# A change to a kernel

A Trainium2 kernel in raw Bass. Each change is traced through the code before it is run; then its result is given, and at the end why.

## The inputs

From the reference program:

~~~python
kernel_name = 'mk_early_fusion_d1_tok_img1024_r4_a8685e'
~~~

The reference program's inputs, by name, type and shape:

~~~text
x: float32 [8, 256, 64, 2]
txt: float32 [8, 512, 256]
L0_tok_log_dt: float32 [256]
L0_tok_inv_A_real: float32 [256, 64]
L0_tok_A_imag: float32 [256, 64]
L0_tok_B_ri: float32 [256, 64, 2]
L0_attn_Wq: float32 [256, 1024]
L0_attn_Wk: float32 [256, 256]
L0_attn_Wv: float32 [256, 256]
L0_attn_Wo: float32 [1024, 256]
L0_ffn_Wr: float32 [256, 8]
L0_ffn_br: float32 [8]
L0_ffn_W1: float32 [8, 256, 512]
L0_ffn_b1: float32 [8, 512]
L0_ffn_W2: float32 [8, 512, 256]
L0_ffn_b2: float32 [8, 256]
~~~

## The kernel

This version passes the check below. Parts that the changes do not touch are left out, as marked.

~~~python
import math
from contextlib import ExitStack
import numpy as np
import concourse.bass as bass
from concourse import mybir
P = 128
NB, SEQ, D = 8, 768, 256
IMG, TXT = 256, 512
NS = 64
HEADS, KV, DH = 16, 4, 64
GH = HEADS // KV
TT = SEQ // P
IT = IMG // P
KC = D // P
TOK = NB * SEQ
NE, FF, TOPK = 8, 512, 2
FC = FF // P
EPS = 1e-5
LOADED = (5 * KC + 3) * 16
NIT = NB * KV
# ... lines 21 to 26 stand in the diff
U32 = mybir.dt.uint32
ALU = mybir.AluOpType
ACT = mybir.ActivationFunctionType
AX = mybir.AxisListType
def hold(eng, sem, value):
    eng.wait_ge(sem, value)
    eng.nop(nofuse=True)
class Tally:
    def __init__(self, eng, sem, base=0):
        self.eng, self.sem, self.base, self.n = eng, sem, base, 0
    def mark(self, ins):
        self.n += 1
        ins.then_inc(self.sem, 1)
        return self.n
    def link(self, ins):
        self.eng.wait_ge(self.sem, self.base + self.mark(ins))
def vandermonde(nc, sem, io, ident, img_d, wq, wk, wv, wo, wr, br, loaded):
    AN, BN = 4, 64
    GM = NB * AN
    HH = IMG // P
# ... lines 47 to 50 left out
    with ExitStack() as ctx:
        def sb(name, shape, dt=F32):
            return ctx.enter_context(nc.sbuf_tensor(name, shape, dt))
# ... lines 54 to 57 left out
        ex = [sb(f"ex{n}", [P, HH]) for n in range(6)]
# ... lines 59 to 61 left out
        b2 = sb("b2", [P, HH, NS, 2])
# ... lines 63 to 78 left out
        stored = sem("v_stored")
        id_ready, known, sq_ready = sem("v_id_ready"), sem("v_known"), sem("v_sq_ready")
        with nc.Block() as block:
            @block.sync
            def _(sp):
                sp.dma_start(logdt[:], io["log_dt"].rearrange("(a p) -> p a", p=P), allow_slow_non_contiguous=True).then_inc(loaded_a, 16)
                sp.dma_start(inva[:], io["inv_A_real"].rearrange("(a p) n -> p a n", p=P)).then_inc(loaded_a, 16)
                sp.dma_start(aim[:], io["A_imag"].rearrange("(a p) n -> p a n", p=P)).then_inc(loaded_a, 16)
                sp.dma_start(bri[:], io["B_ri"].rearrange("(a p) n r -> p a n r", p=P)).then_inc(loaded_a, 16)
                for c in range(NB):
                    sp.dma_start(cnat[:, c], io["x"][c].rearrange("(a p) n r -> p a n r", p=P)).then_inc(loaded_c, 16)
                for c in range(KC):
                    rows = slice(P * c, P * c + P)
                    sp.dma_start(wv[:, c], io["Wv"][rows]).then_inc(loaded, 16)
                    for h in range(2):
                        half = slice(DH // 2 * h, DH // 2 * (h + 1))
                        for w, name in ((wk, "Wk"), (wq, "Wq")):
                            sp.dma_start(w[:, c, h].rearrange("p (x d) -> p x d", d=DH // 2),
                                         io[name][rows].rearrange("p (x d) -> p x d", d=DH)[:, :, half]).then_inc(loaded, 16)
                sp.dma_start(wo[:], io["Wo"].rearrange("(k p) n -> p k n", p=P)).then_inc(loaded, 16)
                sp.dma_start(wr[:], io["Wr"].rearrange("(k p) n -> p k n", p=P)).then_inc(loaded, 16)
                sp.dma_start(br[:], io["br"].unsqueeze(0).to_broadcast([P, NE])).then_inc(loaded, 16)
                out = img_d.rearrange("c (q j) (a b) -> j a c q b", j=4, a=AN)
                for hh in range(HH):
                    sp.wait_ge(bank_out, 4 * (hh + 1))
                    for j in range(4):
                        for a in range(AN):
                            row = AN * NB * j + NB * a
                            sp.dma_start(out[j, a][:, hh * 32:hh * 32 + 32, :], kt[row:row + NB, hh * 32:hh * 32 + 32, :]).then_inc(stored, 16)
                sp.wait_ge(stored, 16 * HH * 4 * AN)
                sp.wait_ge(loaded, LOADED)
            @block.gpsimd
            def _(pool):
                pool.memset(ident[:], 0.0).then_inc(id_ready, 1)
                pool.wait_ge(id_ready, 1)
                pool.affine_select(out=ident[:], in_=ident[:], compare_op=ALU.not_equal, fill=1.0, base=0,
                                   pattern=[[-1, P]], channel_multiplier=1).then_inc(id_ready, 1)
            @block.scalar
            def _(act):
                act.wait_ge(loaded_a, 64)
                act.activation(nat[0][:], inva[:].rearrange("p a n -> p (a n)"), ACT.Exp).then_inc(exp_done, 1)
                for stage, k in enumerate(SQUARE):
                    act.wait_ge(known, stage + 1)
                    b = slice(k // 2 + 1, k + 1)
                    act.activation(square(0, k // 2), wre[:, :, b], ACT.Square)
                    act.activation(square(1, k // 2), wim[:, :, b], ACT.Square).then_inc(sq_ready, 1)
                for q in range(4):
                    act.wait_ge(tr_c, q + 1)
                    act.activation(ct[:].rearrange("p r h c -> p c r h")[:, 2 * q:2 * q + 2],
                                   ps[:, 1 + q].rearrange("p (c r h) -> p c r h", c=2, r=2), ACT.Copy).then_inc(ct_ready, 1)
                for q in range(8):
                    act.wait_ge(bank_full, q + 1)
                    act.activation(kt[:, 8 * q:8 * q + 8, :], ps[:, q].rearrange("p (q b) -> p q b", b=BN), ACT.Copy).then_inc(bank_out, 1)
            @block.tensor
            def _(pe):
# ... lines 134 to 160 left out
            def _(v):
# ... lines 162 to 231 left out
                for q in range(4):
                    heads = slice(P // 4 * q, P // 4 * (q + 1))
                    shape = [P, P // 4, AN, NB]
                    t1, t2, t3, t4 = (tm[k][:, 0:AN * NB * P // 4].rearrange("p (h a c) -> p h a c", a=AN, c=NB) for k in range(4))
                    cr, ci = (ct[:, k, heads].unsqueeze(2).to_broadcast(shape) for k in range(2))
                    br, bi = (b[:, heads].unsqueeze(3).to_broadcast(shape) for b in (bare, baim))
# ... lines 238 to 244 left out
def attention(nc, sem, io, ident, img_d, oT_d, wq, wk, wv, loaded):
# ... lines 246 to 251 left out
    RING = 4
    HL = 2 * DH
    HH = DH // 2
    TURN = [(0, 0), (0, 1), (1, 0), (1, 1)]
    Q_USES = [(1 + 2 * n, "q", c, h) for n, (c, h) in enumerate(TURN)]
# ... lines 257 to 259 left out
    USES = [Q_USES, Q_USES + N_USES, Q_USES + K_USES, Q_USES + V_USES]
# ... lines 261 to 263 left out
    PAIRS = [("q", 0), ("q", 1)]
    ROTS = [PAIRS, PAIRS, PAIRS + [("k", 0), ("k", 1)], PAIRS]
# ... lines 266 to 271 left out
    Q_MOVES, K_MOVES = 4 * GH, 8
    with ExitStack() as ctx:
        def sb(name, shape, dt=F32):
            return ctx.enter_context(nc.sbuf_tensor(name, shape, dt))
        table = sb("a_table", [P, 2, 2, SEQ])
        x, st, mv = sb("a_x", [P, TT, D]), sb("a_st", [P, TT, 6]), sb("a_mv", [P, TT, 2])
# ... lines 278 to 292 left out
        X = ctx.enter_context(nc.psum_tensor("ps_x", [P, 512], F32))[:]
        table_in, xnow_in, x_in, norm_dve = sem("a_table_in"), sem("a_xnow_in"), sem("a_x_in"), sem("a_norm_dve")
# ... lines 295 to 299 left out
        def wait(eng, s, value):
            if not isinstance(value, int) or value > 0:
                eng.wait_ge(s, value)
        def loop(eng, iteration, drain):
            for g in range(KV):
                iteration(0, g)
            with eng.Fori(1, NB - 1) as b:
                for g in range(KV):
                    iteration(b, g)
            for g in range(KV):
                iteration(NB - 1, g)
            if drain:
                drain()
# ... lines 313 to 319 left out
        def uses(b, g):
            if last_batch(b) and g == KV - 1:
                return []
            rows = USES[g][:len(Q_USES)] if last_batch(b) else USES[g]
            return [(use_no(b, g, n), s, job, c, h, rot_no(b, g, n // 2), n // 2 + sum(len(u) for u in ROTS[:g])) for n, (s, job, c, h) in enumerate(rows)]
        def rots(b, g):
            if last_batch(b) and g == KV - 1:
                return []
            rows = PAIRS if last_batch(b) else ROTS[g]
# ... lines 329 to 333 left out
        def where(s):
            s %= STEPS
            return (s // GRP) % 2, (s % GRP) // 2, s % 2, s // GRP // 2
        with nc.Block() as block:
            @block.sync
            def _(sp):
# ... lines 340 to 378 left out
            def _(pe):
# ... lines 380 to 433 left out
                def iteration(b, g):
                    i, par = b * KV + g, g % 2
                    now = {s: rest for rest in uses(b, g) for s in (rest[1],)}
                    for s in range(STEPS):
                        scores(b, g, s)
                        if s in now:
                            n, _, job, c, h, _, _ = now[s]
# ... lines 441 to 458 left out
            def _(act):
# ... lines 460 to 508 left out
                def iteration(b, g):
                    i = b * KV + g
                    now = {s: rest for rest in uses(b, g) for s in (rest[1],)}
                    for s in range(STEPS):
# ... lines 513 to 515 left out
                        if s in now:
                            n, _, job, c, h, rot, at = now[s]
# ... lines 518 to 531 left out
            def _(pool):
                with pool.Fori(0, NIT * STEPS // RING) as k:
                    for s in range(RING):
                        hold(pool, inv_ready, k * RING + s + 1)
                        pool.tensor_scalar(prob[:, s, :], prob[:, s, :], inv[:, s:s + 1], 1.0, ALU.mult, ALU.mult).then_inc(norm_ready, 1)
            @block.vector
            def _(v):
# ... lines 539 to 568 left out
                def norm(n, part):
# ... lines 570 to 578 left out
                    elif part == 2:
# ... lines 580 to 582 left out
                        v.wait_ge(norm_dve, k.base + k.n)
# ... lines 584 to 598 left out
                def copy_v(n, par, g):
                    wait(v, pv_done, (n - 1) * NG)
                    v.tensor_copy(val[:, par], vraw[:, :, DH * g:DH * g + DH]).then_inc(v_ready, 1)
                def maxima(i, s):
                    v.wait_ge(scores_ready, i * STEPS + s + 1)
                    v.tensor_reduce(nmax[:, s % RING:s % RING + 1], S[:, s % 2, :, 0:HALF], AX.XY, ALU.max, negate=True).then_inc(max_ready, 1)
                def invert(i, s):
                    v.wait_ge(exp_ready, i * STEPS + s + 1)
                    v.reciprocal(inv[:, s % RING:s % RING + 1], rsum[:, s % RING:s % RING + 1]).then_inc(inv_ready, 1)
                def iteration(b, g):
                    i, par = b * KV + g, g % 2
                    moved = {"q": (q_in[par], (b * 2 + (g // 2 + 1)) * (Q_MOVES * 16)), "k": (k_in[1], (b * 2 + 2) * (K_MOVES * 16))}
# ... lines 611 to 623 left out
                for part in range(6):
                    norm(0, part)
                v.wait_ge(table_in, 16)
                for rot, (job, c) in enumerate(FIRST_ROTS):
                    for part in range(5):
                        rotate(rot, rot, job, c, part, len(N_USES) + 2 * rot + 2, None)
# ... lines 630 to 636 stand in the diff
            return ctx.enter_context(nc.sbuf_tensor(name, shape, dt))
        below, ones = sb("r_below", [P, P]), sb("r_ones", [P, P])
        eight = sb("r_eight", [P, NE])
# ... lines 640 to 646 stand in the diff
        hot = sb("r_hot", [P, TOPK, TT, NE])
        mask, off, slot = sb("r_mask", [P, TT, NE]), sb("r_off", [P, TT, NE]), sb("r_slot", [P, TT, NE])
        pick = sb("r_pick", [P, TOPK, TT, NE])
# ... lines 650 to 656 stand in the diff
        L = ctx.enter_context(nc.psum_tensor("ps_rl", [P, 512], F32))
        C = ctx.enter_context(nc.psum_tensor("ps_rc", [P, 2, TT, NE], F32))
        const = sem("r_const")
        h_in = [sem(f"r_h_in{q}") for q in range(2)]
        oT_in = [sem(f"r_oT_in{q}") for q in range(3)]
        oT_free, h1_ready, var_ready, sd_ready, xn_ready = (sem(f"r_{n}") for n in ("oT_free", "h1_ready", "var_ready", "sd_ready", "xn_ready"))
        rstd_ready, run_ready, xn_free = sem("r_rstd_ready"), sem("r_run_ready"), sem("r_xn_free")
# ... lines 664 to 673 stand in the diff
                iteration(k * 2 + 1, 1)
                iteration(k * 2 + 2, 0)
            iteration(NB - 1, 1)
            drain()
        first = lambda b: isinstance(b, int) and b == 0
        with nc.Block() as block:
            @block.sync
            def _(sp):
                oT_b = oT_d.rearrange("(b g) p h s -> b p g h s", g=KV)
                sp.nop().then_inc(oT_free, 3)
                def load(b):
                    for t in range(TT):
                        sp.wait_ge(oT_free, b * TT + t + 1)
                        for g in range(KV):
                            sp.dma_start(oT[:, t % 3, g], oT_b[b][:, g, :, P * t:P * t + P]).then_inc(oT_in[t % 3], 16)
                assert NE == NB
                with sp.Fori(0, NB) as b:
                    load(b)
                    sp.dma_start(w1[:, b], io["W1"][b].rearrange("(c p) f -> p c f", p=P)).then_inc(weights_in, 16)
                    sp.dma_start(b1[:, b], io["b1"][b].unsqueeze(0).to_broadcast([P, FF])).then_inc(weights_in, 16)
                    sp.dma_start(w2[:, b], io["W2"][b].rearrange("(c p) f -> p c f", p=P)).then_inc(weights_in, 16)
                    sp.dma_start(b2[:, b], io["b2"][b].unsqueeze(0).to_broadcast([P, D])).then_inc(weights_in, 16)
                sp.wait_ge(weights_in, 4 * NE * 16)
# ... lines 697 to 704 stand in the diff
            def _(pool):
                pool.memset(ones[:], 1.0).then_inc(const, 1)
                pool.wait_ge(const, 1)
                pool.affine_select(out=below[:], in_=ones[:], compare_op=ALU.is_gt, fill=0.0, base=0,
                                   pattern=[[1, P]], channel_multiplier=-1).then_inc(const, 1)
# ... lines 710 to 716 stand in the diff
                        hold(pool, idx_ready, k * 2 + q + 2)
                        for t in range(TT):
                            for e in range(TOPK):
                                pool.indirect_dma_start(out=xs_d, out_offset=bass.IndirectOffsetOnAxis(ap=idx[:, q, e, t:t + 1], axis=0),
                                                        in_=xn[:, q, t, :], in_offset=None).then_inc(scattered[q], 16)
                        pool.wait_ge(scattered[q], k * (TT * TOPK * 16) + TT * TOPK * 16)
                        pool.nop().then_inc(xn_free, 1)
            @block.tensor
            def _(pe):
                def project(b, t):
                    pe.wait_ge(oT_in[t % 3], b * (TT // 3 * KV * 16) + (t // 3 + 1) * KV * 16)
                    pe.wait_ge(h1_ready, b * TT + t + 1)
# ... lines 729 to 745 left out
                def counts(b):
                    pe.wait_ge(mask_ready, b + 2)
                    pe.wait_ge(idx_ready, b + 1)
                    m = mask[:].rearrange("p t e -> p (t e)")
                    pe.matmul(C[:, 0].rearrange("p t e -> p (t e)"), below[:], m, start=True, stop=True)
                    pe.matmul(C[:, 1].rearrange("p t e -> p (t e)"), ones[:], m, start=True, stop=True).then_inc(count_done, 1)
# ... lines 752 to 758 left out
                    if not first(b):
                        counts(b - 1)
                def drain():
                    turn(NB - 1, 1)
                    logits(NB - 1)
                    counts(NB - 1)
                pe.wait_ge(const, 4)
                loop(iteration, drain, pe)
            @block.scalar
            def _(act):
                def root(b):
                    act.wait_ge(var_ready, b + 1)
                    act.activation(sd[:], ve[:], ACT.Sqrt).then_inc(sd_ready, 1)
                def turned(b):
                    for n in range(3):
                        act.wait_ge(tr_done, b * 3 + n + 1)
                        act.activation(xT[:].rearrange("p c s -> p (c s)")[:, 512 * n:512 * n + 512], XT[:, n], ACT.Copy).then_inc(xT_ready, 1)
# ... lines 776 to 781 stand in the diff
                def iteration(b, q):
                    if not first(b):
                        turned(b - 1)
                        if not isinstance(b, int):
# ... lines 786 to 791 stand in the diff
                    turned(NB - 1)
                    exp_gap(NB - 1)
                loop(iteration, drain, act)
            @block.vector
            def _(v):
                def add(b, q, t):
                    if t == 0:
                        v.wait_ge(h_in[q], (b >> 1) * 32 + 32)
                    if t < TT:
                        v.wait_ge(oT_free, b * TT + t + 4)
                        v.tensor_tensor(h1[:, b, t, :], A[:, t % 3, 0:D], h1[:, b, t, :], ALU.add).then_inc(h1_ready, 1)
                    if t > 0:
                        hold(v, h1_ready, b * TT + t + 3)
                        v.bn_stats(st[:, t - 1, :], h1[:, b, t - 1, :]).then_inc(norm_dve, 1)
                def norm(b, q):
# ... lines 807 to 811 left out
                    v.wait_ge(norm_dve, k.base + k.n)
                    v.tensor_scalar(ve[:], mv[:, :, 1], EPS, None, ALU.add).then_inc(var_ready, 1)
# ... lines 814 to 817 left out
                    k.link(v.tensor_scalar(y2[:], y2[:], -0.5, 1.5, ALU.mult, ALU.add))
                    assert k.n == NORM
                    v.tensor_tensor(rstd[:], y[:], y2[:], ALU.mult).then_inc(rstd_ready, 1)
# ... lines 821 to 827 stand in the diff
                    v.wait_ge(lg_done, b + 1)
                    k.mark(v.tensor_tensor(lg[:], L[:, 0:TT * NE].rearrange("p (t e) -> p t e", e=NE), br[:].unsqueeze(1).to_broadcast([P, TT, NE]), ALU.add))
                    hold(v, pick_dve, k.base + k.n)
                    for t in range(TT):
                        k.mark(v.max(m8[:, t, :], lg[:, t, :]))
                    hold(v, pick_dve, k.base + k.n)
                    for t in range(TT):
                        k.mark(v.max_index(i8[:, t, :], m8[:, t, :], lg[:, t, :]))
                    v.wait_ge(pick_dve, k.base + k.n)
                    k.link(v.tensor_copy(top[:], i8[:, :, 0:TOPK]))
                    for e in range(TOPK):
                        k.mark(v.tensor_tensor(hot[:, e], eight[:].unsqueeze(1).to_broadcast([P, TT, NE]),
                                               top[:, :, e:e + 1].to_broadcast([P, TT, NE]), ALU.is_equal))
                    v.wait_ge(pick_dve, k.base + k.n)
                    assert k.n == PICK
                    v.tensor_tensor(mask[:], hot[:, 0], hot[:, 1], ALU.add).then_inc(mask_ready, 1)
                    v.tensor_tensor(dl[:], m8[:, :, 1], m8[:, :, 0], ALU.subtract).then_inc(gap_ready, 1)
                def place(b, q):
                    k = Tally(v, place_dve, b * PLACE)
# ... lines 847 to 854 stand in the diff
                        out = off[:, t + 1, :] if t < TT - 1 else run[:]
                        k.link(v.tensor_tensor(out, off[:, t, :], C[:, 1, t, :], ALU.add))
                    k.link(v.tensor_tensor(slot[:], off[:], C[:, 0], ALU.add))
                    for e in range(TOPK):
                        k.mark(v.tensor_tensor(pick[:, e], hot[:, e], slot[:], ALU.mult))
# ... lines 860 to 866 stand in the diff
                    for t in range(TT + 1):
                        add(b, q, t)
                        if not first(b) and t == LOGITS_AT:
                            choose(b - 1)
                    norm(b, q)
                    if not first(b):
                        place(b - 1, 1 - q)
# ... lines 874 to 888 stand in the diff
    jr, e, start, ind = (sb(f"t_{x}", [P, NT]) for x in ("jr", "e", "start", "ind"))
    k = Tally(v, dve)
    link, mark = k.link, k.mark
    mark(v.tensor_copy(tail_i[:], run[:]))
    mark(v.memset(e[:], 0.0))
    mark(v.memset(start[:], 0.0))
    link(v.tensor_tensor(n[:], run[:], base[:], ALU.subtract))
# ... lines 896 to 902 stand in the diff
    link(v.tensor_scalar(last[:], end[:, NE - 1:NE], -1.0, None, ALU.add))
    link(v.tensor_scalar(jr[:], j[:], last[:], None, ALU.min))
    for x in range(NE - 1):
        link(v.tensor_scalar(ind[:], jr[:], end[:, x:x + 1], None, ALU.is_ge))
        mark(v.tensor_tensor(e[:], e[:], ind[:], ALU.add))
        link(v.scalar_tensor_tensor(out=start[:], in0=ind[:], scalar=cnt[:, x:x + 1], in1=start[:], op0=ALU.mult, op1=ALU.add))
# ... lines 909 to 922 stand in the diff
        HT = ctx.enter_context(nc.psum_tensor("ps_et", [P, 2, 512], F32))
        Y = ctx.enter_context(nc.psum_tensor("ps_ey", [P, 2, 512], F32))
# ... lines 925 to 941 stand in the diff
            for n in range(RING):
                tile(NT - RING + n, n)
        def more(j, ahead):
            return not (isinstance(j, int) and j + ahead >= NT)
        def at(table, j):
            return table[0:1, bass.ds(j, 1)]
        with nc.Block() as block:
            @block.sync
            def _(sp):
                def load(j, n):
                    row = sp.value_load(at(src_i, j), min_val=0, max_val=SLOTS - P)
                    sp.dma_start(x[:, n, :], xs_d[bass.ds(row, P), :]).then_inc(x_in[n], 16)
                for n in range(RING):
# ... lines 955 to 961 stand in the diff
            def _(pe):
                def turn_x(j, n):
                    q = n % 2
                    pe.wait_ge(x_in[n], (j >> 2) * 16 + 16)
                    wait(pe, xT_ready, j - 1)
                    for c in range(KC):
                        last = pe.transpose(X[:, q, P * c:P * c + P], x[:, n, P * c:P * c + P], ident[:])
                    last.then_inc(xt_done, 1)
                def up(j, q, ex):
                    pe.wait_ge(xT_ready, j + 1)
                    wait(pe, h_ready, j - 1)
# ... lines 973 to 975 left out
                def turn_h(j, q):
                    pe.wait_ge(h_ready, j + 1)
                    wait(pe, hT_ready, j - 1)
# ... lines 979 to 981 left out
                def down(j, q, ex):
                    pe.wait_ge(hT_ready, j + 1)
                    wait(pe, y_ready, j - 1)
# ... lines 985 to 989 left out
                def tile(j, n):
                    q = n % 2
                    if more(j, 1):
                        turn_x(j + 1, (n + 1) % RING)
                    up(j, q, expert(j))
                    if not (isinstance(j, int) and j == 0):
                        down(j - 1, 1 - q, expert(j - 1))
                    turn_h(j, q)
# ... lines 998 to 1001 left out
            def _(act):
                def copy_x(j, q):
                    act.wait_ge(xt_done, j + 1)
                    wait(act, h_done, j - 1)
                    act.activation(xT[:, q, :], X[:, q, 0:D], ACT.Copy).then_inc(xT_ready, 1)
                def relu_h(j, q):
# ... lines 1008 to 1029 stand in the diff
                    ex = v.value_load(at(exp_i, j), min_val=0, max_val=NE - 1)
                    v.wait_ge(h_done, j + 1)
                    wait(v, ht_done, j - 1)
                    v.tensor_tensor(h[:, q, :], H[:, q, :], b1[:, bass.ds(ex, 1), :].rearrange("p o f -> p (o f)"), ALU.add).then_inc(h_ready, 1)
                def bias_y(j, n):
# ... lines 1035 to 1121 stand in the diff
        def sem(name):
            return ctx.enter_context(nc.semaphore(name))
        ident = sb("ident", [P, P])
        wo, wr, br = sb("wo", [P, KV * 2, D]), sb("wr", [P, KC, NE]), sb("br", [P, NE])
        with ExitStack() as held:
            def early(name, shape):
                return held.enter_context(nc.sbuf_tensor(name, shape, F32))
            wq, wk, wv = early("wq", [P, KC, 2, HEADS * DH // 2]), early("wk", [P, KC, 2, KV * DH // 2]), early("wv", [P, KC, KV * DH])
            loaded = sem("loaded")
# ... lines 1131 to 1148 stand in the diff
    angle = inv_freq[:, None] * np.arange(SEQ, dtype=f)[None, :]
    both = np.tile(np.stack([np.cos(angle), np.sin(angle)], 1), (P // (DH // 2), 1, 1))
    return np.ascontiguousarray(np.stack([both * f(DH ** -0.5), both], 1).astype(f))
_INS = ["x", "txt", "L0_tok_log_dt", "L0_tok_inv_A_real", "L0_tok_A_imag", "L0_tok_B_ri",
# ... lines 1153 to 1169 left out
~~~

## The check

Each version is built for the chip and then run in the instruction-level simulator with its race detector on. The run must end, and the outputs must be finite and agree with the reference within bounds. A version can fail by a data race, a semaphore race, a deadlock, NaN or inf, wrong values, a read of memory that it has not written, or a refusal by the build. The simulator fills memory that was never written with NaN and refuses most reads of bytes that still belong to an earlier tile. The race detector takes semaphore waits and drains, with what follows from them, as order. Queue order serves between TensorE's matmuls and transposes, except in the row-tile case below; on another engine it does not order a compute instruction's write after an earlier compute instruction's read, whatever the distance. It also counts as data races, when nothing orders them, two engines on one PSUM bank and 32-partition quadrant, reads included; two matmuls from different row tiles of one tiling mode into one bank and quadrant; and two Pool instructions in which different Q7 cores both read or both write the same 16 partitions, the cores being counted from each operand's start partition. A wait on an engine's compute instruction covers its earlier compute instructions. Most reads of SBUF or PSUM bytes last written under another tensor's name are refused, padding included.

## Change 1, to the kernel above

~~~diff
--- before.py
+++ after.py
@@ -21,6 +21,7 @@
 STRIDE = TOK + P
 SLOTS = NE * STRIDE
 NT = TOK * TOPK // P + NE
+DX = D + 8
 F32 = mybir.dt.float32
 F32R = mybir.dt.float32r
 I32 = mybir.dt.int32
@@ -630,7 +631,7 @@
                 v.wait_ge(x_out, len(FIRST))
                 copy_v(0, 0, 0)
                 loop(v, iteration, lambda: invert(NIT - 1, STEPS - 1))
-def route(nc, sem, io, ident, img_d, oT_d, xs_d, h1, pos, gate, run, base, exp_i, src_i, tail_i, move, wo, wr, br, weights, weights_in):
+def route(nc, sem, io, ident, img_d, oT_d, xs_d, acc_d, h1, run, base, exp_i, src_i, tail_i, held_by, wo, wr, br, weights, weights_in):
     w1, w2, b1, b2 = weights
     with ExitStack() as ctx:
         def sb(name, shape, dt=F32):
@@ -640,7 +641,7 @@
         oT = sb("r_oT", [P, 3, KV, 2, P])
         st, mv = sb("r_st", [P, TT, 6]), sb("r_mv", [P, TT, 2])
         ve, sd, y, y2, rstd = (sb(f"r_s{n}", [P, TT]) for n in range(5))
-        xn = sb("r_xn", [P, 2, TT, D])
+        xn = sb("r_xn", [P, 2, TT, DX])
         xT = sb("r_xT", [P, KC, SEQ])
         lg, m8, i8 = sb("r_lg", [P, TT, NE]), sb("r_m8", [P, TT, 8]), sb("r_i8", [P, TT, 8], U32)
         top = sb("r_top", [P, TT, TOPK])
@@ -650,7 +651,8 @@
         posf = sb("r_posf", [P, TOPK, TT])
         idx = sb("r_idx", [P, 2, TOPK, TT], U32)
         gr = sb("r_gr", [P, TT])
-        tile_no, zeros = sb("r_tile_no", [P, NT]), sb("r_zeros", [P, D])
+        tile_no, pads = sb("r_tile_no", [P, NT]), sb("r_pads", [P, DX])
+        tok_i = sb("r_tok_i", [P, NB, TT], I32)
         dl, ex, den = (sb(f"r_g{n}", [P, TT]) for n in range(3))
         A = ctx.enter_context(nc.psum_tensor("ps_ra", [P, 3, 512], F32))
         XT = ctx.enter_context(nc.psum_tensor("ps_rx", [P, 3, 512], F32))
@@ -664,10 +666,11 @@
         tr_done, xT_ready, lg_done = sem("r_tr_done"), sem("r_xT_ready"), sem("r_lg_done")
         mask_ready, count_done, gap_ready, ex_ready, idx_ready = (sem(f"r_{n}") for n in ("mask_ready", "count_done", "gap_ready", "ex_ready", "idx_ready"))
         table_dve, table_ready, zeroed = (sem(f"r_{n}") for n in ("table_dve", "table_ready", "zeroed"))
+        h_stored = sem("r_h_stored")
         norm_dve, pick_dve, place_dve = sem("r_norm_dve"), sem("r_pick_dve"), sem("r_place_dve")
         scattered = [sem(f"r_scattered{q}") for q in range(2)]
         TURN_AT, LOGITS_AT = 2, 3
-        NORM, PICK, PLACE = 2 * TT + 4, 2 * TT + 4, TT + 8
+        NORM, PICK, PLACE = 2 * TT + 4, 2 * TT + 4, TT + 7
         def loop(iteration, drain, eng):
             iteration(0, 0)
             with eng.Fori(0, (NB - 2) // 2) as k:
@@ -697,8 +700,9 @@
                 sp.wait_ge(table_ready, 1)
                 for x in range(NE):
                     row = sp.value_load(tail_i[0:1, x:x + 1], min_val=x * STRIDE, max_val=x * STRIDE + TOK)
-                    sp.dma_start(xs_d[bass.ds(row, P), :], zeros[:]).then_inc(zeroed, 16)
+                    sp.dma_start(xs_d[bass.ds(row, P), :], pads[:]).then_inc(zeroed, 16)
                 sp.wait_ge(zeroed, 16 * NE)
+                sp.wait_ge(h_stored, 16 * NB)
                 for q in range(2):
                     sp.wait_ge(scattered[q], NB // 2 * TT * TOPK * 16)
             @block.gpsimd
@@ -710,7 +714,12 @@
                 pool.iota(eight[:], [[1, NE]], base=0, channel_multiplier=0, allow_small_or_imprecise_dtypes=True).then_inc(const, 1)
                 pool.iota(base[:], [[STRIDE, NE]], base=0, channel_multiplier=0, allow_small_or_imprecise_dtypes=True).then_inc(const, 1)
                 pool.iota(tile_no[:], [[1, NT]], base=0, channel_multiplier=0, allow_small_or_imprecise_dtypes=True).then_inc(const, 1)
-                pool.memset(zeros[:], 0.0).then_inc(const, 1)
+                pool.memset(pads[:], 0.0).then_inc(const, 1)
+                pool.memset(xn[:, :, :, D + 5:DX], 0.0).then_inc(const, 1)
+                pool.iota(tok_i[:], [[SEQ, NB], [P, TT]], base=0, channel_multiplier=1).then_inc(const, 1)
+                pool.wait_ge(const, 6)
+                pool.memset(pads[:, D + 1:D + 1 + TOPK], -2.0).then_inc(const, 1)
+                pool.iota(pads[:, D:D + 1].bitcast(I32), [[0, 1]], base=TOK, channel_multiplier=1).then_inc(const, 1)
                 pool.nop().then_inc(xn_free, 2)
                 with pool.Fori(0, NB // 2) as k:
                     for q in range(2):
@@ -776,6 +785,9 @@
                 def exp_gap(b):
                     act.wait_ge(gap_ready, b + 1)
                     act.activation(ex[:], dl[:], ACT.Exp).then_inc(ex_ready, 1)
+                def store(b):
+                    act.wait_ge(h1_ready, b * TT + (TT + 3))
+                    act.dma_start(acc_d[bass.ds(b * SEQ, SEQ), :].rearrange("(t p) d -> p t d", p=P), h1[:, b]).then_inc(h_stored, 16)
                 def load(b, q):
                     act.dma_start(h1[:, b, 0:IT, :], img_d[b].rearrange("(t p) d -> p t d", p=P)).then_inc(h_in[q], 16)
                     act.dma_start(h1[:, b, IT:TT, :], io["txt"][b].rearrange("(t p) d -> p t d", p=P)).then_inc(h_in[q], 16)
@@ -786,6 +798,7 @@
                             load(b + 1, 1 - q)
                         exp_gap(b - 1)
                     root(b)
+                    store(b)
                 load(0, 0)
                 load(1, 1)
                 def drain():
@@ -821,7 +834,7 @@
                     v.wait_ge(rstd_ready, b + 1)
                     v.wait_ge(xn_free, b + 1)
                     for t in range(TT):
-                        last = v.tensor_scalar(xn[:, q, t, :], h1[:, b, t, :], mv[:, t, 0:1], rstd[:, t:t + 1], ALU.subtract, ALU.mult)
+                        last = v.tensor_scalar(xn[:, q, t, 0:D], h1[:, b, t, :], mv[:, t, 0:1], rstd[:, t:t + 1], ALU.subtract, ALU.mult)
                     last.then_inc(xn_ready, 1)
                 def choose(b):
                     k = Tally(v, pick_dve, b * PICK)
@@ -847,8 +860,10 @@
                     v.wait_ge(ex_ready, b + 1)
                     k.link(v.tensor_scalar(den[:], ex[:], 1.0, None, ALU.add))
                     k.link(v.reciprocal(gr[:], den[:]))
-                    v.tensor_copy(gate[:, b, 0, :], gr[:])
-                    v.tensor_tensor(gate[:, b, 1, :], ex[:], gr[:], ALU.mult)
+                    v.tensor_copy(xn[:, q, :, D].bitcast(I32), tok_i[:, b, :])
+                    v.tensor_copy(xn[:, q, :, D + 1:D + 1 + TOPK], top[:])
+                    v.tensor_copy(xn[:, q, :, D + 3], gr[:])
+                    v.tensor_tensor(xn[:, q, :, D + 4], ex[:], gr[:], ALU.mult)
                     v.wait_ge(count_done, b + 1)
                     k.link(v.tensor_copy(off[:, 0, :], run[:]))
                     for t in range(TT):
@@ -860,7 +875,6 @@
                     v.wait_ge(place_dve, k.base + k.n)
                     k.mark(v.tensor_reduce(posf[:], pick[:], AX.X, ALU.add))
                     v.wait_ge(place_dve, k.base + k.n)
-                    k.mark(v.tensor_copy(pos[:, b, :, :], posf[:]))
                     assert k.n == PLACE, k.n
                     v.tensor_copy(idx[:, q], posf[:]).then_inc(idx_ready, 1)
                 def iteration(b, q):
@@ -874,15 +888,15 @@
                 def drain():
                     choose(NB - 1)
                     place(NB - 1, 1)
-                    tile_table(v, sb, table_dve, run, base, tile_no, exp_i, src_i, tail_i, move).then_inc(table_ready, 1)
+                    tile_table(v, sb, table_dve, run, base, tile_no, exp_i, src_i, tail_i, held_by).then_inc(table_ready, 1)
                 v.nop().then_inc(h1_ready, 3)
                 v.nop().then_inc(mask_ready, 1)
                 v.nop().then_inc(idx_ready, 1)
-                v.wait_ge(const, 6)
+                v.wait_ge(const, 10)
                 v.tensor_copy(run[:], base[:]).then_inc(run_ready, 1)
                 v.wait_ge(run_ready, 1)
                 loop(iteration, drain, v)
-def tile_table(v, sb, dve, run, base, j, exp_i, src_i, tail_i, move):
+def tile_table(v, sb, dve, run, base, j, exp_i, src_i, tail_i, held_by):
     n, cnt, end = sb("t_n", [P, NE]), sb("t_cnt", [P, NE]), sb("t_end", [P, NE])
     ni = sb("t_ni", [P, NE], I32)
     last = sb("t_last", [P, 1])
@@ -896,7 +910,6 @@
     link(v.tensor_scalar(ni[:], n[:], float(P - 1), None, ALU.add))
     link(v.tensor_scalar(ni[:], ni[:], 7, None, ALU.arith_shift_right))
     link(v.tensor_copy(cnt[:], ni[:]))
-    mark(v.tensor_scalar(move[:], cnt[:], float(P), -float(STRIDE), ALU.mult, ALU.add))
     link(v.tensor_copy(end[:, 0:1], cnt[:, 0:1]))
     for x in range(1, NE):
         link(v.tensor_tensor(end[:, x:x + 1], end[:, x - 1:x], cnt[:, x:x + 1], ALU.add))
@@ -909,14 +922,18 @@
     link(v.tensor_tensor(start[:], jr[:], start[:], ALU.subtract))
     link(v.tensor_scalar(start[:], start[:], float(P), None, ALU.mult))
     mark(v.tensor_copy(exp_i[:], e[:]))
+    link(v.tensor_scalar(ind[:], j[:], last[:], None, ALU.is_gt))
+    mark(v.scalar_tensor_tensor(out=held_by[:], in0=ind[:], scalar=-2.0 * NE, in1=e[:], op0=ALU.mult, op1=ALU.add))
     return v.scalar_tensor_tensor(out=src_i[:], in0=e[:], scalar=float(STRIDE), in1=start[:], op0=ALU.mult, op1=ALU.add)
-def experts(nc, sem, ident, xs_d, ys_d, exp_i, src_i, pos, move, weights):
+def experts(nc, sem, ident, xs_d, acc_d, exp_i, src_i, held_by, weights):
     RING = 4
     w1, w2, b1, b2 = weights
     with ExitStack() as ctx:
         def sb(name, shape, dt=F32):
             return ctx.enter_context(nc.sbuf_tensor(name, shape, dt))
-        x, xT = sb("e_x", [P, RING, D]), sb("e_xT", [P, 2, D])
+        x, xT = sb("e_x", [P, RING, DX]), sb("e_xT", [P, 2, D])
+        is_it, share = sb("e_is_it", [P, RING, TOPK]), sb("e_share", [P, RING, TOPK])
+        gate, row_i = sb("e_gate", [P, RING]), sb("e_row_i", [P, RING], U32)
         h, hT, y = sb("e_h", [P, 2, FF]), sb("e_hT", [P, 2, FF]), sb("e_y", [P, RING, D])
         X = ctx.enter_context(nc.psum_tensor("ps_ex", [P, 2, 512], F32))
         H = ctx.enter_context(nc.psum_tensor("ps_eh", [P, 2, 512], F32))
@@ -925,17 +942,13 @@
         x_in = [sem(f"e_x_in{q}") for q in range(RING)]
         xt_done, xT_ready, h_done, h_ready, ht_done, hT_ready, y_done, y_ready = (
             sem(f"e_{n}") for n in ("xt_done", "xT_ready", "h_done", "h_ready", "ht_done", "hT_ready", "y_done", "y_ready"))
-        stored = [sem(f"e_stored{q}") for q in range(RING)]
+        added, gate_dve, gate_ready, bias_ready = sem("e_added"), sem("e_gate_dve"), sem("e_gate_ready"), sem("e_bias_ready")
         def wait(eng, s, value):
             if not isinstance(value, int) or value > 0:
                 eng.wait_ge(s, value)
-        where, moved, past = (sb(f"e_{x}", [P, NB * TOPK * TT]) for x in ("where", "moved", "past"))
-        pos_dve = sem("e_pos_dve")
-        def loop(eng, tile, between=None):
+        def loop(eng, tile):
             for n in range(RING):
                 tile(n, n)
-            if between:
-                between()
             with eng.Fori(1, NT // RING - 1) as k:
                 for n in range(RING):
                     tile(k * RING + n, n)
@@ -955,7 +968,8 @@
                     load(n, n)
                 def tile(j, n):
                     if more(j, RING):
-                        sp.wait_ge(xt_done, j + 1)
+                        hold(sp, xt_done, j + 1)
+                        hold(sp, gate_ready, j + 1)
                         load(j + RING, n)
                 loop(sp, tile)
             @block.tensor
@@ -1008,22 +1022,23 @@
                     act.wait_ge(ht_done, j + 1)
                     wait(act, y_done, j - 1)
                     act.activation(hT[:, q, :], HT[:, q, :], ACT.Relu).then_inc(hT_ready, 1)
-                def store(j, n):
-                    act.wait_ge(y_ready, j + 1)
-                    act.dma_start(ys_d[j], y[:, n, :]).then_inc(stored[n], 16)
                 def tile(j, n):
                     q = n % 2
                     if more(j, 1):
                         copy_x(j + 1, 1 - q)
                     relu_h(j, q)
-                    if not (isinstance(j, int) and j < 2):
-                        store(j - 2, (n - 2) % RING)
                 copy_x(0, 0)
                 loop(act, tile)
-                for n in (2, 3):
-                    store(NT - RING + n, n)
-                for n in range(RING):
-                    act.wait_ge(stored[n], NT // RING * 16)
+            @block.gpsimd
+            def _(pool):
+                def tile(j, n):
+                    hold(pool, y_ready, j + 1)
+                    if not (isinstance(j, int) and j == 0):
+                        hold(pool, added, j * 16)
+                    pool.indirect_dma_start(out=acc_d, out_offset=bass.IndirectOffsetOnAxis(ap=row_i[:, n:n + 1], axis=0),
+                                            in_=y[:, n, :], in_offset=None, compute_op=ALU.add).then_inc(added, 16)
+                loop(pool, tile)
+                pool.wait_ge(added, NT * 16)
             @block.vector
             def _(v):
                 def bias_h(j, q):
@@ -1035,87 +1050,34 @@
                     q = n % 2
                     ex = v.value_load(at(exp_i, j), min_val=0, max_val=NE - 1)
                     v.wait_ge(y_done, j + 1)
-                    wait(v, stored[n], (j >> 2) * 16)
-                    v.tensor_tensor(y[:, n, :], Y[:, q, 0:D], b2[:, bass.ds(ex, 1), :].rearrange("p o f -> p (o f)"), ALU.add).then_inc(y_ready, 1)
+                    wait(v, added, (j - RING + 1) * 16)
+                    v.tensor_tensor(y[:, n, :], Y[:, q, 0:D], b2[:, bass.ds(ex, 1), :].rearrange("p o f -> p (o f)"), ALU.add).then_inc(bias_ready, 1)
+                    hold(v, bias_ready, j + 1)
+                    v.tensor_scalar(y[:, n, :], y[:, n, :], gate[:, n:n + 1], None, ALU.mult).then_inc(y_ready, 1)
+                def gates(j, n):
+                    hold(v, x_in[n], (j >> 2) * 16 + 16)
+                    if not (isinstance(j, int) and j < RING):
+                        hold(v, added, (j - RING + 1) * 16)
+                    v.tensor_copy(row_i[:, n:n + 1], x[:, n, D:D + 1].bitcast(U32))
+                    v.tensor_tensor(is_it[:, n, :], x[:, n, D + 1:D + 1 + TOPK], held_by[:, bass.ds(j, 1)].to_broadcast([P, TOPK]), ALU.is_equal).then_inc(gate_dve, 1)
+                    hold(v, gate_dve, j * 2 + 1)
+                    v.tensor_tensor(share[:, n, :], is_it[:, n, :], x[:, n, D + 3:D + 3 + TOPK], ALU.mult).then_inc(gate_dve, 1)
+                    hold(v, gate_dve, j * 2 + 2)
+                    v.tensor_tensor(gate[:, n:n + 1], share[:, n, 0:1], share[:, n, 1:2], ALU.add).then_inc(gate_ready, 1)
                 def tile(j, n):
                     bias_h(j, n % 2)
+                    gates(j, n)
                     if not (isinstance(j, int) and j == 0):
                         bias_y(j - 1, (n - 1) % RING)
-                def renumber():
-                    k = Tally(v, pos_dve)
-                    k.link(v.tensor_copy(where[:], pos[:].rearrange("p b k t -> p (b k t)")))
-                    k.link(v.tensor_copy(moved[:], where[:]))
-                    for x in range(NE - 1):
-                        k.link(v.tensor_scalar(past[:], where[:], float((x + 1) * STRIDE), None, ALU.is_ge))
-                        k.link(v.scalar_tensor_tensor(out=moved[:], in0=past[:], scalar=move[:, x:x + 1], in1=moved[:], op0=ALU.mult, op1=ALU.add))
-                    k.link(v.tensor_copy(pos[:].rearrange("p b k t -> p (b k t)"), moved[:]))
-                loop(v, tile, renumber)
+                loop(v, tile)
                 bias_y(NT - 1, RING - 1)
-def combine(nc, sem, ys_d, h1, pos, gate, out):
-    with ExitStack() as ctx:
-        def sb(name, shape, dt=F32):
-            return ctx.enter_context(nc.sbuf_tensor(name, shape, dt))
-        idx = sb("c_idx", [P, 2, TOPK, TT], U32)
-        gt = sb("c_gt", [P, 2, TOPK, TT])
-        yg = sb("c_yg", [P, 2, TOPK, TT, D])
-        part, res = sb("c_part", [P, TT, D]), sb("c_res", [P, 2, TT, D])
-        idx_ready, gt_ready, part_ready, res_ready = (sem(f"c_{n}") for n in ("idx_ready", "gt_ready", "part_ready", "res_ready"))
-        gathered = [sem(f"c_gathered{q}") for q in range(2)]
-        stored = [sem(f"c_stored{q}") for q in range(2)]
-        with nc.Block() as block:
-            @block.vector
-            def _(v):
-                def indices(b, q):
-                    v.tensor_copy(gt[:, q], gate[:, b, :, :]).then_inc(gt_ready, 1)
-                    v.tensor_copy(idx[:, q], pos[:, b, :, :]).then_inc(idx_ready, 1)
-                def total(b, k, q):
-                    v.wait_ge(gathered[q], k * (TT * TOPK * 16) + TT * TOPK * 16)
-                    v.wait_ge(gt_ready, b + 1)
-                    for t in range(TT):
-                        last = v.scalar_tensor_tensor(out=part[:, t, :], in0=yg[:, q, 0, t, :], scalar=gt[:, q, 0, t:t + 1], in1=h1[:, b, t, :],
-                                                      op0=ALU.mult, op1=ALU.add)
-                    last.then_inc(part_ready, 1)
-                    v.wait_ge(part_ready, b + 1)
-                    v.wait_ge(stored[q], k * 16 + 16)
-                    for t in range(TT):
-                        last = v.scalar_tensor_tensor(out=res[:, q, t, :], in0=yg[:, q, 1, t, :], scalar=gt[:, q, 1, t:t + 1], in1=part[:, t, :],
-                                                      op0=ALU.mult, op1=ALU.add)
-                    last.then_inc(res_ready, 1)
-                    v.wait_ge(res_ready, b + 1)
-                indices(0, 0)
-                indices(1, 1)
-                with v.Fori(0, NB // 2 - 1) as k:
-                    for q in range(2):
-                        total(k * 2 + q, k, q)
-                        indices(k * 2 + q + 2, q)
-                for q in range(2):
-                    total(NB - 2 + q, NB // 2 - 1, q)
-            @block.gpsimd
-            def _(pool):
-                with pool.Fori(0, NB // 2) as k:
-                    for q in range(2):
-                        hold(pool, idx_ready, k * 2 + q + 1)
-                        for t in range(TT):
-                            for e in range(TOPK):
-                                pool.indirect_dma_start(out=yg[:, q, e, t, :], out_offset=None, in_=ys_d.rearrange("t p d -> (t p) d"),
-                                                        in_offset=bass.IndirectOffsetOnAxis(ap=idx[:, q, e, t:t + 1], axis=0)).then_inc(gathered[q], 16)
-            @block.sync
-            def _(sp):
-                for q in range(2):
-                    sp.nop().then_inc(stored[q], 16)
-                with sp.Fori(0, NB // 2) as k:
-                    for q in range(2):
-                        sp.wait_ge(res_ready, k * 2 + q + 1)
-                        sp.dma_start(out[k * 2 + q].rearrange("(t p) d -> p t d", p=P), res[:, q]).then_inc(stored[q], 16)
-                for q in range(2):
-                    sp.wait_ge(stored[q], NB // 2 * 16 + 16)
 def program(nc, x, txt, log_dt, inv_A_real, A_imag, B_ri, Wq, Wk, Wv, Wo, Wr, br, W1, b1, W2, b2, rotary, out):
     io = dict(x=x, txt=txt, log_dt=log_dt, inv_A_real=inv_A_real, A_imag=A_imag, B_ri=B_ri, Wo=Wo, Wr=Wr, br=br,
               W1=W1, b1=b1, W2=W2, b2=b2, rotary=rotary, Wq=Wq, Wk=Wk, Wv=Wv)
     img_d = nc.dram_tensor("img_d", (NB, IMG, D), F32, kind="Internal").ap()
     oT_d = nc.dram_tensor("oT_d", (NIT, P, 2, SEQ), F32, kind="Internal").ap()
-    xs_d = nc.dram_tensor("xs_d", (SLOTS, D), F32, kind="Internal").ap()
-    ys_d = nc.dram_tensor("ys_d", (NT, P, D), F32, kind="Internal").ap()
+    acc_d = nc.dram_tensor("acc_d", (TOK + P, D), F32, kind="Internal").ap()
+    xs_d = nc.dram_tensor("xs_d", (SLOTS, DX), F32, kind="Internal").ap()
     with ExitStack() as ctx:
         def sb(name, shape, dt=F32):
             return ctx.enter_context(nc.sbuf_tensor(name, shape, dt))
@@ -1131,18 +1093,22 @@
             vandermonde(nc, sem, io, ident, img_d, wq, wk, wv, wo, wr, br, loaded)
             attention(nc, sem, io, ident, img_d, oT_d, wq, wk, wv, loaded)
         h1 = sb("h1", [P, NB, TT, D])
-        pos = sb("pos", [P, NB, TOPK, TT], U32)
-        gate = sb("gate", [P, NB, TOPK, TT])
         run, base = sb("run", [P, NE]), sb("base", [P, NE])
         exp_i, src_i = sb("exp_i", [P, NT], I32), sb("src_i", [P, NT], I32)
-        tail_i, move = sb("tail_i", [P, NE], I32), sb("move", [P, NE])
+        tail_i, held_by = sb("tail_i", [P, NE], I32), sb("held_by", [P, NT])
         with ExitStack() as held:
             def weight(name, shape):
                 return held.enter_context(nc.sbuf_tensor(name, shape, F32))
             weights = (weight("ew1", [P, NE, KC, FF]), weight("ew2", [P, NE, FC, D]), weight("eb1", [P, NE, FF]), weight("eb2", [P, NE, D]))
-            route(nc, sem, io, ident, img_d, oT_d, xs_d, h1, pos, gate, run, base, exp_i, src_i, tail_i, move, wo, wr, br, weights, sem("weights_in"))
-            experts(nc, sem, ident, xs_d, ys_d, exp_i, src_i, pos, move, weights)
-        combine(nc, sem, ys_d, h1, pos, gate, out)
+            route(nc, sem, io, ident, img_d, oT_d, xs_d, acc_d, h1, run, base, exp_i, src_i, tail_i, held_by, wo, wr, br, weights, sem("weights_in"))
+            experts(nc, sem, ident, xs_d, acc_d, exp_i, src_i, held_by, weights)
+        with nc.Block() as block:
+            @block.sync
+            def _(sp):
+                copied = sem("copied")
+                for b in range(NB):
+                    sp.dma_start(out[b].rearrange("(p t) d -> p (t d)", p=P), acc_d[SEQ * b:SEQ * b + SEQ, :].rearrange("(p t) d -> p (t d)", p=P)).then_inc(copied, 16)
+                sp.wait_ge(copied, 16 * NB)
 def rotary_tables():
     f = np.float32
     inv_freq = (f(1.0) / f(10000.0) ** (np.arange(0, DH, 2, dtype=f) / f(DH))).astype(f)
~~~

### Trace

1. Hunks in order.
- `DX = D + 8` = 264.
- `route` takes `acc_d` and `held_by`, and loses `pos`, `gate`, `move`.
- `r_xn` widens to `[P, 2, TT, 264]`. `r_pads` `[P, 264]`, int32 `r_tok_i` and `r_h_stored` are new.
- `PLACE` becomes TT+7.
- SP writes `pads` to the tails and waits for `h_stored`.
- Pool sets the pads and the token table; `const` now ends at 10.
- ACT stores `h1` into `acc_d`. `norm` writes columns 0:D.
- `place` writes token, experts and gates into columns D..D+4. The `pos` mark goes.
- `tile_table` drops `move` and adds `held_by`.
- `experts` gets wider `e_x`, the gate tiles, `added`, `gate_dve`, `gate_ready` and `bias_ready`. An accumulating scatter on Pool replaces the `ys_d` stores. `renumber` goes.
- `combine` goes. `acc_d` has TOK+P rows, `xs_d` is `(SLOTS, DX)`, and a final copy writes `out`.

2. Does `const` cover the pads? The increments are ones 1, below 2, eight 3, base 4, tile_no 5, pads 6, xn tail 7, tok_i 8. `pool.wait_ge(const, 6)` therefore covers the full `pads` memset before the -2.0 memset (9) and the iota of column D (10). Those two touch different columns. DVE waits for 10 and SP reads `pads` only after `table_ready`. The scatter reads `xn` columns D+5:DX after `idx_ready`, which DVE raises after `v.wait_ge(const, 10)`. Ordered.

3. Are the new `xn` columns rewritten under a running scatter? `norm(b, q)` waits for `xn_free` ≥ b+1. The seed is 2, so b=2 needs 3, meaning batch 0's scatters have landed. `place(b, q)` comes later on DVE. Its last instruction raises `idx_ready`, and Pool holds for b+2 against a seed of 1, which covers the earlier column writes. The middle batch b=4 needs `xn_free` 5, that is batches 0..2. Batch 7 needs 8, that is batches 0..5. That closes both sides.

4. `place` count: `den`, `gr`, `off` 0, six sums, `slot`, two `pick`, `posf` = 3+6+1+2+1 = 13 = TT+7. The wait before the assertion covers `posf` before the `idx` copy. `top` is read before `k.link(v.tensor_copy(off...))`, whose wait covers that read before the next `choose` writes `top`. `ex` is rewritten by ACT after the next `gap_ready`, a later DVE instruction.

5. Token numbers: `tok_i` is b·768 + t·128 + p, at most 6143, exact below 2^24. It is written through an int32 view, DMAs move the bits without a cast, and `row_i` reads them through a U32 view. `[P, TT]` views at a 264-element step stay inside each partition. Legal on VectorE.

6. `store(b)`: `h1_ready` is 3 + 6b + 6 once batch b has been added, equal to the wait `b * TT + (TT + 3)`: 9, 33 for b=4, 51 for b=7. `h1[:, b]` is not written afterwards. There are eight stores (iterations 0, three pairs, 7), and SP waits for 128, the full sum. The rows written are b·768..b·768+767, which together are 0..6143.

7. `tile_table`: `last` exists before `ind` is recomputed as j > last, with `link` around it. `held_by` is e, or e-16 (-16..-9) for surplus tiles, and never equals -2 or an expert there. `src_i` is the final DVE instruction with `table_ready`, so its completion covers `held_by`. The removed `move` was a mark counted by the `Tally` itself, so no count breaks.

8. `experts`, ring and semaphores. `gates(0)` waits for `x_in[0]` 16, then `gate_dve` 1 and 2, and raises `gate_ready` to 1. `gates(4)` waits for `added` 16: tile 0's scatter has landed, so `row_i[:, 0]` and `gate[:, 0]` may change. `bias_y(3)` in the loop waits for 0, `bias_y(4)` for 16. The last, `bias_y(103)`, waits for 1600, tiles 0..99. Tile 50 in `gates` waits for 752, tiles 0..46. SP reloads `x[:, n]` only after `xt_done` and `gate_ready` ≥ j+1, which cover PE's and DVE's reads.

9. Is `gate` visible in `bias_y`? `hold(v, bias_ready, j + 1)` waits on a DVE instruction issued after `gates(j)`, so it covers the gate write and the first `y` write. `y_ready` comes with the scaled `y`.

10. Can it deadlock? DVE in tile j needs the scatter of j-4. That needs `y_ready` of j-4, raised in DVE's tile j-3. Pool needs only `added` j·16 and `y_ready` j+1. No cycle appears. NT is 12288/128+8 = 104, and Pool ends at 1664.

11. Do accumulates collide? The Trainium skill's DMA page says an accumulate reads its destination and writes it later with nothing holding the bytes, and that indices must be unique within one DMA. `hold(pool, added, j * 16)` serialises tiles. A token occurs once per expert, and pad p names row TOK+p, so at most 127 distinct pad rows fall in a tile. Both conditions hold.

12. That accumulate also reads its destination, so who wrote those rows first? Rows 0..6143: `store`, joined by `sp.wait_ge(h_stored, 16 * NB)`. Rows 6144..6271 are named by `pool.iota(pads[:, D:D+1].bitcast(I32), [[0, 1]], base=TOK, channel_multiplier=1)`. The printed writers of `acc_d` are `store` (768·8 rows, ending at 6143) and the scatter itself. The tensor is Internal and nothing initialises its last P rows.

13. Are pad rows really reached? An expert with n routed rows uses ceil(n/128) tiles, and its last tile includes 128·ceil(n/128) - n pads. Only if all eight counts are multiples of 128 is there none, which is practically excluded. For such a row the gate is 0 and `y` is 0, yet the DMA still computes old + 0 with old never written. The simulator holds NaN there, and NaN + 0 stays NaN. The mask makes the addend harmless but does not remove the read.

14. Does it reach `out`? The final copy takes `acc_d[SEQ * b:SEQ * b + SEQ]`, rows below 6144, so the NaN stays in the spare rows. The output would be right; the offence is the read itself. The remaining doubt is whether the destination read of an accumulating DMA is inspected.

15. Space: `h1` 49152, expert weights 90112, `wo` 8192, and route's large tiles near 36 KiB stay clear of 208 KiB.

16. Ordering, counts and values hold. One fault remains: the first scatter tile with a padding row reads `acc_d` rows that no instruction wrote. It follows on every schedule. The forecast is a read of unwritten memory; a pass remains possible if that destination read goes unchecked, since `out` never takes those rows.

Verdict before the run: it reads memory that it has not written, or goes out of bounds (chance of passing: 40 in 100).

### Result

The version passed the check. It also gave the right result on a Trainium2 chip.

## Why change 1 passed

A near version read memory that it had not written, or went out of bounds:

~~~text
RuntimeError: Attempt to read data for sbuf tensor r_xn (id: 97) accessed memory that's potentially conflicting with
  - a_probT (line 276, 
~~~

From that version to this one (the hunks that bear on the fault; 8 others are left out):

~~~diff
--- before.py
+++ after.py
@@ -652,8 +652,6 @@
         idx = sb("r_idx", [P, 2, TOPK, TT], U32)
         gr = sb("r_gr", [P, TT])
-        tile_no, pads = sb("r_tile_no", [P, NT]), sb("r_pads", [P, NE, DX])
-        tok_i, tok_1 = sb("r_tok_i", [P, NB, TT], I32), sb("r_tok_1", [P, NB, TT])
-        miss, miss_b, miss_u = sb("r_miss", [P, TT, NE]), sb("r_miss_b", [P, NE]), sb("r_miss_u", [P, NE])
-        miss_m, miss_d = sb("r_miss_m", [NE, 1]), sb("r_miss_d", [P, NE])
+        tile_no, pads = sb("r_tile_no", [P, NT]), sb("r_pads", [P, DX])
+        tok_i = sb("r_tok_i", [P, NB, TT], I32)
         dl, ex, den = (sb(f"r_g{n}", [P, TT]) for n in range(3))
         A = ctx.enter_context(nc.psum_tensor("ps_ra", [P, 3, 512], F32))
@@ -720,7 +716,9 @@
                 pool.iota(tile_no[:], [[1, NT]], base=0, channel_multiplier=0, allow_small_or_imprecise_dtypes=True).then_inc(const, 1)
                 pool.memset(pads[:], 0.0).then_inc(const, 1)
-                pool.memset(miss_d[:], 0.0).then_inc(const, 1)
+                pool.memset(xn[:, :, :, D + 5:DX], 0.0).then_inc(const, 1)
                 pool.iota(tok_i[:], [[SEQ, NB], [P, TT]], base=0, channel_multiplier=1).then_inc(const, 1)
-                pool.iota(tok_1[:], [[SEQ, NB], [P, TT]], base=1, channel_multiplier=1, allow_small_or_imprecise_dtypes=True).then_inc(const, 1)
+                pool.wait_ge(const, 6)
+                pool.memset(pads[:, D + 1:D + 1 + TOPK], -2.0).then_inc(const, 1)
+                pool.iota(pads[:, D:D + 1].bitcast(I32), [[0, 1]], base=TOK, channel_multiplier=1).then_inc(const, 1)
                 pool.nop().then_inc(xn_free, 2)
                 with pool.Fori(0, NB // 2) as k:
@@ -899,20 +889,11 @@
                     choose(NB - 1)
                     place(NB - 1, 1)
-                    v.nop().then_inc(miss_ready, 1)
                     tile_table(v, sb, table_dve, run, base, tile_no, exp_i, src_i, tail_i, held_by).then_inc(table_ready, 1)
-                    v.wait_ge(miss_turned, 1)
-                    v.tensor_reduce(miss_m[:], L[0:NE, 0:P], AX.X, ALU.max).then_inc(pads_dve, 1)
-                    v.wait_ge(pads_dve, 1)
-                    v.tensor_scalar(miss_d[0:NE, :], ident[0:NE, 0:NE], miss_m[:], None, ALU.mult).then_inc(diag_ready, 1)
-                    v.memset(pads[:, :, D + 1:D + 1 + TOPK], -2.0)
-                    v.wait_ge(spread, 1)
-                    v.tensor_scalar(pads[:, :, D].bitcast(I32), A[:, 0, 0:NE], -1.0, 0.0, ALU.add, ALU.max).then_inc(pads_ready, 1)
                 v.nop().then_inc(h1_ready, 3)
                 v.nop().then_inc(mask_ready, 1)
                 v.nop().then_inc(idx_ready, 1)
-                v.wait_ge(const, 9)
+                v.wait_ge(const, 10)
                 v.tensor_copy(run[:], base[:]).then_inc(run_ready, 1)
-                v.memset(miss_u[:], 0.0).then_inc(run_ready, 1)
-                v.wait_ge(run_ready, 2)
+                v.wait_ge(run_ready, 1)
                 loop(iteration, drain, v)
 def tile_table(v, sb, dve, run, base, j, exp_i, src_i, tail_i, held_by):
@@ -1097,4 +1077,5 @@
     img_d = nc.dram_tensor("img_d", (NB, IMG, D), F32, kind="Internal").ap()
     oT_d = nc.dram_tensor("oT_d", (NIT, P, 2, SEQ), F32, kind="Internal").ap()
+    acc_d = nc.dram_tensor("acc_d", (TOK + P, D), F32, kind="Internal").ap()
     xs_d = nc.dram_tensor("xs_d", (SLOTS, DX), F32, kind="Internal").ap()
     with ExitStack() as ctx:
@@ -1120,6 +1101,13 @@
                 return held.enter_context(nc.sbuf_tensor(name, shape, F32))
             weights = (weight("ew1", [P, NE, KC, FF]), weight("ew2", [P, NE, FC, D]), weight("eb1", [P, NE, FF]), weight("eb2", [P, NE, D]))
-            route(nc, sem, io, ident, img_d, oT_d, xs_d, out, h1, run, base, exp_i, src_i, tail_i, held_by, wo, wr, br, weights, sem("weights_in"))
-            experts(nc, sem, ident, xs_d, out, exp_i, src_i, held_by, weights)
+            route(nc, sem, io, ident, img_d, oT_d, xs_d, acc_d, h1, run, base, exp_i, src_i, tail_i, held_by, wo, wr, br, weights, sem("weights_in"))
+            experts(nc, sem, ident, xs_d, acc_d, exp_i, src_i, held_by, weights)
+        with nc.Block() as block:
+            @block.sync
+            def _(sp):
+                copied = sem("copied")
+                for b in range(NB):
+                    sp.dma_start(out[b].rearrange("(p t) d -> p (t d)", p=P), acc_d[SEQ * b:SEQ * b + SEQ, :].rearrange("(p t) d -> p (t d)", p=P)).then_inc(copied, 16)
+                sp.wait_ge(copied, 16 * NB)
 def rotary_tables():
     f = np.float32
~~~

The easiest place to break was the row width. `r_xn` grew from 256 to `DX` = 264 columns, and the scatter reads whole rows through `in_=xn[:, q, t, :]`. `norm` writes columns 0:256 and `place` writes 256 to 260. Only `pool.memset(xn[:, :, :, D + 5:DX], 0.0)` writes 261 to 263. `v.wait_ge(const, 10)` puts it before the first `idx_ready` that releases a scatter.

The near version has no such memset, and its message refuses a read of `r_xn` against bytes of `a_probT`: padding still held under the attention tensor's name. The rule, from the check and the message, is that most reads of SBUF or PSUM bytes need a last write under the tensor's own name, padding included. The message does not name the instruction; the scatter is the likely reader.

The suspected `acc_d` rows 6144 to 6271 do start unwritten, and the accumulate does read those of them that a tile's padding rows name. They take a zero addend, and the final copy takes only rows below 6144, so whatever they hold reaches no output. The simulator run did not refuse that read; whether it inspects an accumulate's destination is not shown. For rows 0 to 6143, `sp.wait_ge(h_stored, 16 * NB)` and `hold(pool, added, j * 16)` keep the sums right, as the skill's DMA rule on accumulates requires. The chip's result was right as well.

The trace in hindsight. Steps 12 and 13 have the facts right, but step 13 turned "the destination read of an accumulate meets unwritten DRAM" into "the offence is the read itself" (worded so in step 14), and step 16 called it the one remaining fault, following "on every schedule", while keeping a pass possible. The check does list a read of memory that the version has not written; that it applies this to the destination read of an accumulate was assumed. Step 14 had already named this doubt and found that `acc_d[SEQ * b:SEQ * b + SEQ]` excludes the spare rows. The printed check says memory never written is filled with NaN, and refuses most reads of SBUF or PSUM bytes left under another tensor's name. `acc_d` is a separate Internal DRAM tensor, so no printed line gives its spare rows an earlier owner, and any NaN there stays away from `out`. That left the forecast resting on the simulator's handling of the accumulate read alone, which could not be settled from the code; the run shows only that it was not refused.

Step 2 did close the real risk, the `D + 5:DX` columns, correctly but without marking it as the riskiest access. The recounts hold: 13 marks, waits 33 and 51, 752 and 1600, 104 tiles.

To carry over. When a row gains padding and a DMA moves the whole row, find a writer for every column under that tensor's name. For spare rows of a float32 DRAM tensor such as `acc_d` here, touched only by accumulates, ask whether anything else, an output included, reads them before calling it a failure.
